# Gated cross-attention followed by mixture-of-experts self-attention with residuals

A Trainium2 kernel in raw Bass, and a series of changes to it. Each change is traced through the code, then its result is given.

`program` runs two blocks one after the other: `cross_attention` writes `x1` and its row statistics `x1_norm`, and `expert_attention` normalises `x1`, attends over eight heads with expert-mixed values, and adds the gated result. In each block the sync, gpsimd, scalar, vector and tensor engines run their own instruction streams, ordered only by counted semaphores. Most matrix operands are kept as a high and a low half; in most of the matmuls `PASSES` combines these in three products. In `expert_attention` a batch is a sequence of numbered steps; `PLAN` places the shared tensor tiles in those steps, `ps_r` gives them three banks in the rotation of `ORDER`, and the loops overlap the end of batch b with the start of batch b + 1. In `cross_attention` the vector engine collects `bn_stats` in `x1_stats`, and `keep_stats` copies them per batch into `all_stats`.

## The inputs

The reference program's inputs, by name, type and shape:

~~~text
x: float32 [8, 512, 512]
ctx_1024: float32 [8, 512, 512]
g_xattn: float32 [1]
g_ffn: float32 [1]
L0_xattn_w_sim: float32 [1536]
L0_xattn_b_sim: float32 [1]
L0_xattn_W_qv: float32 [2048, 512]
L0_xattn_b_qv: float32 [512]
L0_ffn_Wq: float32 [512, 512]
L0_ffn_Wk: float32 [512, 512]
L0_ffn_Ws: float32 [512, 40]
L0_ffn_Wd: float32 [512, 40]
L0_ffn_Wv: float32 [5, 512, 64]
L0_ffn_Wo: float32 [5, 64, 512]
~~~

## The kernel

This version passes the check below. Parts that the changes do not touch are left out, as marked.

~~~python
from contextlib import ExitStack
import concourse.bass as bass
from concourse import mybir
F32 = mybir.dt.float32
F32R = mybir.dt.float32r
I32 = mybir.dt.int32
BF16 = mybir.dt.bfloat16
ALU = mybir.AluOpType
ACT = mybir.ActivationFunctionType
AX_X = mybir.AxisListType.X
P = 128
EPS = 1e-5
PASSES = ((0, 0), (0, 1), (1, 0))
def mean_rstd(dve, part, stats, size, mean, work, rstd, done, count):
    both, diff, var, guess = work[:, 0:2], work[:, 2], work[:, 3], work[:, 4]
    def written(n):
        dve.wait_ge(done, count + n)
    if part == 0:
        by_kind = stats.rearrange("p t k -> p k t")
        dve.tensor_tensor(both, by_kind[:, 1:3], by_kind[:, 4:6], ALU.add).then_inc(done, 1)
        dve.tensor_tensor(diff, by_kind[:, 1], by_kind[:, 4], ALU.subtract).then_inc(done, 1)
    elif part == 1:
# ... lines 23 to 44 left out
ROOT_PARTS = 14
ROOT_STEPS = 17
def cross_attention(nc, x, ctx, ctx_t, g_xattn, w_sim, w_sim_cols, b_sim, w_qv, b_qv, x1, x1_norm):
    B, T, D = x.shape
    NT, ND = T // P, D // P
    assert NT == ND == 4
    with ExitStack() as mem:
        def sb(name, shape, dt=F32):
            return mem.enter_context(nc.sbuf_tensor(name, shape, dt))
        def sem(name):
            return mem.enter_context(nc.semaphore(name))
# ... lines 56 to 104 left out
        ps_s = mem.enter_context(nc.psum_tensor("ps_s", [P, 2, T], F32))
        ps_h = mem.enter_context(nc.psum_tensor("ps_h", [P, 2, T], F32))
        ps_f = mem.enter_context(nc.psum_tensor("ps_f", [P, 2, D], F32))
        ps_t = mem.enter_context(nc.psum_tensor("ps_t", [P, 4, P], F32))
        ps_b = mem.enter_context(nc.psum_tensor("ps_b", [P, T], F32))
# ... lines 110 to 168 left out
        def of(dram, b):
            return dram[bass.ds(b, 1)].rearrange("o p t d -> (o p) t d")
        def cast_hi(act, pair, k, operand):
            return act.activation(pair[:, 0, k, :], operand[:, k, :], ACT.Copy)
        def take_lo(eng, pair, k, operand):
            return eng.tensor_tensor(pair[:, 1, k, :], operand[:, k, :], pair[:, 0, k, :].bitcast(F32), ALU.subtract)
        def stage_loaded(eng, b, t, use):
            eng.wait_ge(slot_loaded[t], b * (3 * 16) + (use + 1) * 16)
# ... lines 177 to 179 left out
        def _(sp):
            def load_x(b, first=False):
                for t in range(NT):
                    if not first:
# ... lines 184 to 192 left out
            def load_residual(b):
                sp.dma_start(x_sb[:], of(x_dram, b)).then_inc(res_loaded, 16)
# ... lines 195 to 229 left out
        def _(pool):
            pool.memset(ident[:], 0.0).then_inc(ident_ready, 1)
            pool.memset(ones[:], 1.0).then_inc(ident_ready, 1)
            pool.wait_ge(ident_ready, 2)
            pool.affine_select(out=ident[:], in_=ident[:], compare_op=ALU.not_equal, fill=1.0, base=0,
                               pattern=[[-1, P]], channel_multiplier=1).then_inc(ident_ready, 1)
            def ctx_lo(b):
                for t in range(NT):
                    pool.wait_ge(c_hi, b * NT + t + 1)
                    take_lo(pool, c_2, t, stage).then_inc(c_lo, 1)
            def rest(b):
                for k in range(ND):
                    pool.wait_ge(et_hi, b * ND + k + 1)
                    take_lo(pool, e_t2, k, e_t).then_inc(et_lo, 1)
                for k in range(ND):
                    pool.wait_ge(eh_hi, b * ND + k + 1)
                    take_lo(pool, eh_t2, k, tmp).then_inc(eh_lo, 1)
                pool.wait_ge(res_loaded, b * 16 + 16)
                pool.wait_ge(bias_ready, 1)
                pool.tensor_tensor(x_sb[:], x_sb[:], bias_row[:].unsqueeze(1).broadcast_to([P, NT, D]),
                                   ALU.add).then_inc(xb_ready, 1)
                for k in range(ND):
                    pool.wait_ge(wec_hi, b * ND + k + 1)
                    take_lo(pool, wec, k, tmp).then_inc(wec_lo, 1)
            ctx_lo(0)
            for n in range(2 * ND):
                pool.wait_ge(w_hi, n + 1)
                take_lo(pool, *((wh, n, wh_raw) if n < ND else (weh, n - ND, weh_raw))).then_inc(w_lo, 1)
            with pool.Fori(0, B - 1) as b:
                rest(b)
                ctx_lo(b + 1)
            rest(B - 1)
# ... lines 262 to 332 left out
        def _(dve):
# ... lines 334 to 341 left out
            def normalise_x(b, t):
                if t == 0:
                    dve.wait_ge(newton, b * ROOT_STEPS + ROOT_STEPS)
                if t >= 2:
                    dve.wait_ge(et_ps, b * NT + t - 1)
                    dve.wait_ge(ew1_ready, b * (NT + 1) + t - 1)
                dve.tensor_scalar(e_sb[:, t % 2, :], stage[:, t, :], mean[:, t:t + 1], rstd[:, t:t + 1],
                                  ALU.subtract, ALU.mult).then_inc(e_ready, 1)
                dve.wait_ge(e_ready, b * NT + t + 1)
                dve.tensor_tensor_reduce(out=junk[:, t % 2, :], in0=e_sb[:, t % 2, :], in1=w1_row[:], scale=1.0,
                                         scalar=0.0, op0=ALU.mult, op1=ALU.add,
                                         accum_out=ew1[:, t:t + 1]).then_inc(ew1_ready, 1)
# ... lines 354 to 365 left out
            def front(b, first):
# ... lines 367 to 382 left out
                if not first:
                    x1_row_stats(b - 1, 1)
            def row_max(b, t):
                dve.wait_ge(s_ready, b * NT + t + 1)
                dve.tensor_reduce(nmax[:, t:t + 1], ps_s[:, t % 2, :], AX_X, ALU.max, negate=True).then_inc(
                    nmax_ready, 1)
            def normalise(b, t):
                dve.wait_ge(a_exp, b * NT + t + 1)
                dve.reciprocal(rden[:, t:t + 1], den[:, t:t + 1]).then_inc(rden_ready, 1)
                dve.wait_ge(rden_ready, b * NT + t + 1)
                dve.tensor_scalar(a_sb[:, t % 2, :], a_sb[:, t % 2, :], rden[:, t:t + 1], None,
                                  ALU.mult).then_inc(a_ready, 1)
            def probs_lo(b, t):
                dve.wait_ge(at_hi, b * NT + t + 1)
                dve.tensor_tensor(a_t2[:, 1, :, t * P:(t + 1) * P], ps_t[:],
                                  a_t2[:, 0, :, t * P:(t + 1) * P].bitcast(F32), ALU.subtract).then_inc(at_lo, 1)
# ... lines 399 to 414 left out
            def attended(b, first, more):
# ... lines 416 to 421 left out
                for k in range(ND):
# ... lines 423 to 426 left out
                    if k == 0:
                        dve.wait_ge(b_pe, b * 4 + 1)
                        dve.tensor_reduce(gmax[:], ps_b[0:1, 0:P], AX_X, ALU.max, negate=True).then_inc(b_dve, 1)
                    elif k == 1:
                        dve.wait_ge(b_pe, b * 4 + 2)
# ... lines 432 to 439 left out
                            root(b + 1, part)
                dve.wait_ge(b_pe, b * 4 + 4)
                for k in range(ND):
                    if k >= 2:
                        dve.wait_ge(hc_ready, b * ND + k - 1)
                    dve.tensor_tensor_reduce(out=junk[:, k % 2, :], in0=e_t[:, k, :], in1=ps_b[:], scale=1.0, scalar=0.0,
                                             op0=ALU.mult, op1=ALU.add, accum_out=hc[:, k:k + 1]).then_inc(hc_ready, 1)
                dve.wait_ge(wraw_loaded, 2 * 16)
                for k in range(ND):
                    dve.wait_ge(hc_ready, b * ND + k + 1)
                    dve.wait_ge(eh_lo, b * ND + k + 1)
                    dve.scalar_tensor_tensor(tmp[:, k, :], wc_raw[:, k, :], hc[:, k:k + 1], we_raw[:, k, :],
                                             ALU.mult, ALU.add).then_inc(wec_ready, 1)
                if not first:
                    keep_stats(b - 1)
                if more:
                    normalise_x(b + 1, 0)
                    normalise_x(b + 1, 1)
                if not first:
                    dve.wait_ge(all_stats_done, b)
            def residual(b, t):
                if t == 0:
                    dve.wait_ge(xb_ready, b + 1)
                dve.wait_ge(feat_ps, b * NT + t + 1)
                dve.scalar_tensor_tensor(x_sb[:, t, :], ps_f[:, t % 2, :], gate[:, 0:1], x_sb[:, t, :],
                                         ALU.mult, ALU.add).then_inc(x1_ready, 1)
            def x1_row_stats(b, t):
                dve.wait_ge(x1_ready, b * NT + t + 1)
                dve.bn_stats(x1_stats[:, t, :], x_sb[:, t, :]).then_inc(x1_stats_done, 1)
            def keep_stats(b):
                dve.wait_ge(x1_stats_done, b * NT + NT)
                dve.tensor_scalar(all_stats[:, bass.ds(b * NT, NT), :], x1_stats[:], 1.0, None,
                                  ALU.mult).then_inc(all_stats_done, 1)
            row_stats(0)
            for part in range(ROOT_PARTS):
                root(0, part)
            dve.wait_ge(const_loaded, 5 * 16)
            normalise_x(0, 0)
            normalise_x(0, 1)
            front(0, True)
            dve.wait_ge(gate_ready, 1)
            dve.tensor_scalar(bias_row[:], bias_row[:], gate[:, 0:1], None, ALU.mult).then_inc(bias_ready, 1)
            softmax(0, True)
            attended(0, True, True)
            with dve.Fori(0, B - 2) as b:
                front(b + 1, False)
                softmax(b + 1, False)
                attended(b + 1, False, True)
            front(B - 1, False)
            softmax(B - 1, False)
            attended(B - 1, False, False)
            for t in range(NT):
                residual(B - 1, t)
            for t in range(NT):
                x1_row_stats(B - 1, t)
            keep_stats(B - 1)
            dve.wait_ge(all_stats_done, B)
            all_rstd = x1_norm[:, 0]
            for part in range(ROOT_PARTS):
# ... lines 499 to 504 left out
        def _(pe):
# ... lines 506 to 521 left out
            def scores(b, t):
# ... lines 523 to 527 left out
                product(ps_s[:, t % 2, :], lambda l, k: es_t2[:, l, k, t * P:(t + 1) * P],
                        lambda r, k: c_t2[:, r, k, :], True, True).then_inc(s_ready, 1)
            def turn_a(b, t):
                pe.wait_ge(a_ready, b * NT + t + 1)
# ... lines 532 to 538 left out
            def attend(b, k):
# ... lines 540 to 544 left out
                product(ps_h[:, k % 2, :], lambda l, j: c_2[:, l, j, k * P:(k + 1) * P],
                        lambda r, j: a_t2[:, r, j, :], True, True).then_inc(ht_ps, 1)
            def row_weights(b, step):
                if step == 0:
                    pe.wait_ge(b_dve, b * 6 + 2)
                    pe.transpose(ps_b[0:1, 0:P], pmax[:], ident[:]).then_inc(b_pe, 1)
                elif step == 1:
                    pe.wait_ge(b_dve, b * 6 + 3)
                    pe.matmul(ps_b[:, 0:1], ones[0:1, :], gmax[:], start=True, stop=True).then_inc(b_pe, 1)
                elif step == 2:
                    pe.wait_ge(bexp_ready, b + 1)
                    pe.matmul(ps_b[:, 0:1], ones[:], bsum[:], start=True, stop=True).then_inc(b_pe, 1)
                else:
                    pe.wait_ge(b_dve, b * 6 + 6)
# ... lines 559 to 562 left out
            def feats(b, t, part):
# ... lines 564 to 575 left out
                else:
                    pe.wait_ge(wec_lo, b * ND + ND)
                    pe.wait_ge(et_lo, b * ND + ND)
                    product(out, lambda l, k: e_t2[:, l, k, cols], lambda r, k: wec[:, r, k, :], False,
                            True).then_inc(feat_ps, 1)
            LAST_FEATS = [(2, 2), (3, 0), (3, 1), (3, 2)]
            def first_feats(b, more):
# ... lines 583 to 610 left out
def expert_attention(nc, x1, x1_norm, g_ffn, wq, wk, w_vsd, wo, out):
    B, T, D = x1.shape
    NT, ND = T // P, D // P
    H, DH = 8, 64
    NV = wo.shape[0]
    E = NV // DH
    NL = H * E
    NX = NV + 2 * NL
    PAIRS = H // 2
    KZ = -(-NV // P)
    SCALE = float(DH) ** -0.5
    assert NT == ND == 4 and 2 * DH == P and w_vsd.shape[1] == NX and wq.shape[1] == D and H * DH == D
    SHARED = KZ * P - NV
    def tile_at(k):
        return min(k * P, NV - P)
    STEPS = H * NT
    LAG = 2
    SPLIT_LAG = LAG + 1
    PV_AT = [NT + LAG + 1, NT + LAG + 2, NT + LAG + 3, NT + LAG + 3]
    SUM_AT = PV_AT[-1] + 1
    TURN_O_AT = SUM_AT + NT + 3
    PAIR = 2 * NT
    PARTS = 2
    VALUE_AT = [5, 12, 18, 23]
    TURN_Z_AT = TURN_O_AT + PAIR * (PAIRS - 1) + 4
    PLAN = {-11: [("turn_y", 0, 0), ("turn_y", 1, 0)], -10: [("turn_y", 2, 0), ("turn_y", 3, 0)]}
    Q_AT = [(-6, -6), (2, 2), (6, 7), (18, 18)]
    K_AT = [(-2, -2), (3, 4), (8, 10), (19, 20)]
    EXPERTS_AT = [-9, -8, -5, -4]
    for p in range(PAIRS):
        PLAN.setdefault(TURN_O_AT + PAIR * p, []).append(("turn_o", p, 0))
        for part in range(PARTS):
            PLAN.setdefault(Q_AT[p][part], []).append(("q", p, part))
            PLAN.setdefault(K_AT[p][part], []).append(("k", p, part))
    for t in range(NT):
        PLAN.setdefault(EXPERTS_AT[t], []).append(("experts", t, 0))
        PLAN.setdefault(TURN_Z_AT + 1 + t, []).append(("result", t, 0))
    PLAN[TURN_Z_AT] = [("turn_z", k, 0) for k in range(KZ)]
    NORMALISE_AT = min(PLAN) - 2
    GATES_AT = EXPERTS_AT[-1] + 1
    CUT = 21
    EARLY = CUT - 2
    assert CUT - STEPS <= min(PLAN) and EARLY - STEPS <= NORMALISE_AT
    assert max(PLAN) < CUT + STEPS and max(PLAN) + 1 < EARLY + STEPS
    RING = 3
    ORDER = []
    for n in range(CUT, CUT + STEPS):
        for what in PLAN.get(n, []) + PLAN.get(n - STEPS, []):
            if what[2] == 0:
                ORDER.append(what[:2])
    assert len(ORDER) % RING == 0 and all(n < CUT for what in ORDER[-RING:] for n in PLAN if what + (0,) in PLAN[n])
    def bank_of(what):
        return ORDER.index(what) % RING
    def ended(n):
        return [what[:2] for what in PLAN.get(n, []) if what[0] not in "qk" or what[2] == PARTS - 1]
    with ExitStack() as mem:
        def sb(name, shape, dt=F32):
            return mem.enter_context(nc.sbuf_tensor(name, shape, dt))
        def sem(name):
            return mem.enter_context(nc.semaphore(name + "_2"))
        ident = sb("ident_2", [P, P])
        gate = sb("gate_2", [P, 1])
# ... lines 673 to 675 left out
        wx2 = sb("wx2", [P, 2, ND, NX], F32R)
        wo2 = sb("wo2", [P, 2, KZ, D], F32R)
        stage = sb("stage_2", [P, NT, D])
        y_t2 = sb("y_t2", [P, 2, ND, T], F32R)
# ... lines 680 to 705 left out
        ps_s = mem.enter_context(nc.psum_tensor("ps_s_2", [P, 2, T], F32))
        ps_p = mem.enter_context(nc.psum_tensor("ps_p_2", [P, 2, NT, P], F32))
        ps_o = mem.enter_context(nc.psum_tensor("ps_o_2", [P, T], F32))
        ps_r = mem.enter_context(nc.psum_tensor("ps_r_2", [P, RING, D], F32))
# ... lines 710 to 767 left out
        WEIGHT_TILES = [(name, k) for name in ("wq", "wk", "wx", "wo") for k in range(KZ if name == "wo" else ND)]
        def of(dram, b):
            return dram[bass.ds(b, 1)].rearrange("o p t d -> (o p) t d")
        def own_rows(name, k):
            return slice(SHARED if (name, k) == ("wo", KZ - 1) else 0, P)
        def weight_tile(name, half, k):
            return weights[name][own_rows(name, k), half, k, :]
        PASS = ([x_res[:, t, :] for t in range(NT)] + [probs[:, i, :] for i in range(2)] +
                [z_tmp[:].rearrange("p t e k -> p (t e k)")[:, i * D:(i + 1) * D] for i in range(2)])
        def passing(name, k):
            turn = WEIGHT_TILES.index((name, k)) % len(PASS)
            return PASS[turn][own_rows(name, k), 0:weights[name].shape[3]]
        def take_weight_lo(eng, name, k):
            eng.wait_ge(w_hi[name], k + 1)
            eng.tensor_tensor(weight_tile(name, 1, k), passing(name, k), weight_tile(name, 0, k).bitcast(F32),
                              ALU.subtract).then_inc(w_lo[name], 1)
        def head_rows(a):
            return slice(a * DH, a * DH + DH)
        COMPARISONS = 2 * (E - 1)
        V_STEPS = 2 * E - 1
        def pair_values(p, half):
            slot = p % 2 * 2
            return v_st[:, slot:slot + 2, :, half, :].rearrange("p a t k -> p t a k")
        Z_STEPS = 2 * H - 1
        def mix_product(eng, done, tiles, b, h):
            p, a = h // 2, h % 2
            zv = z[:, tiles, :].rearrange("p t (e k) -> p t e k", e=E)
            if a == 0:
                eng.wait_ge(attn_ready, b * PAIRS + p + 1)
            eng.wait_ge(coef_ready, b * PAIRS + p + 1)
            if h:
                eng.wait_ge(done, b * Z_STEPS + 2 * h - 1)
# ... lines 800 to 807 left out
        def vector_tiles(p):
            return 1 if p == 1 else 2
        block = mem.enter_context(nc.Block())
        @block.sync
        def _(sp):
            def load_x1(b):
                sp.dma_start(stage[:], of(x1_dram, b)).then_inc(x1_loaded, 16)
            def load_residual(b):
                sp.dma_start(x_res[:], of(x1_dram, b)).then_inc(xres_loaded, 16)
            def spread_q(b, p):
                sp.wait_ge(q_lo, b * PAIRS + p + 1)
                for a in range(2):
                    for half in range(2):
                        sp.dma_start(q_st[head_rows(half), p % 2, a, :, :].bitcast(F32),
                                     q_nat[head_rows(a), :, :].bitcast(F32)).then_inc(q_spread[p % 2], 16)
            def store(b):
                for t in range(NT):
                    sp.wait_ge(out_ready, b * NT + t + 1)
                    sp.dma_start(of(out_dram, b)[:, t, :], x_res[:, t, :]).then_inc(out_stored, 16)
            def steady(b, more):
                spread_q(b, 3)
                spread_q(b + 1, 0)
                if more:
                    sp.wait_ge(yt_ps, b * NT + 2 * NT)
                    load_x1(b + 2)
                spread_q(b + 1, 1)
                spread_q(b + 1, 2)
                store(b)
                sp.wait_ge(out_stored, (b + 1) * NT * 16)
                load_residual(b + 1)
            load_x1(0)
            sources = {"wq": wq, "wk": wk, "wx": w_vsd, "wo": wo}
            for n, (name, k) in enumerate(WEIGHT_TILES):
                if n >= len(PASS):
                    before, i = WEIGHT_TILES[n - len(PASS)]
                    sp.wait_ge(w_lo[before], i + 1)
                into = passing(name, k)
                sp.dma_start(into, sources[name][k * P:k * P + into.shape[0], :]).then_inc(w_loaded[name][k], 16)
            sp.dma_start(gate_raw[:], g_ffn.partition_broadcast(P)).then_inc(gate_loaded, 16)
            sp.wait_ge(w_lo["wx"], NT)
            load_residual(0)
            spread_q(0, 0)
            sp.wait_ge(yt_ps, NT)
            load_x1(1)
            spread_q(0, 1)
            spread_q(0, 2)
            with sp.Fori(0, B - 2) as b:
                steady(b, True)
            steady(B - 2, False)
            spread_q(B - 1, 3)
            store(B - 1)
            sp.wait_ge(out_stored, B * NT * 16)
        @block.gpsimd
        def _(pool):
            pool.memset(ident[:], 0.0).then_inc(cleared, 1)
            pool.memset(beaten[:], 0.0).then_inc(cleared, 1)
            pool.memset(wo2[0:SHARED, :, KZ - 1, :].bitcast(F32), 0.0).then_inc(cleared, 1)
            pool.wait_ge(cleared, 3)
            pool.affine_select(out=ident[:], in_=ident[:], compare_op=ALU.not_equal, fill=1.0, base=0,
                               pattern=[[-1, P]], channel_multiplier=1).then_inc(ident_ready, 1)
            for name, k in WEIGHT_TILES:
                if name in ("wq", "wk"):
                    take_weight_lo(pool, name, k)
            def mix_values(b, p, first=False):
                count = (b * PAIRS + p) * V_STEPS
                if p == 0:
                    pool.wait_ge(pick_ready, b + 1)
                    pool.wait_ge(xv_ready, b * NT + NT)
                if p >= 2 or not first:
                    pool.wait_ge(v_lo, b * PAIRS + p - 1)
                acc = v_acc[:, p % 2]
                shape = [P, NT, 2, DH]
                for e in range(E):
                    pool.tensor_tensor(v_tmp[:] if e else acc, xv[:, :, e, :].unsqueeze(2).broadcast_to(shape),
                                       pick[:, 0, :, 2 * p:2 * p + 2, e].unsqueeze(3).broadcast_to(shape),
                                       ALU.mult).then_inc(v_steps, 1)
                    pool.wait_ge(v_steps, count + 2 * e + (0 if e else 1))
                    if e:
                        pool.tensor_tensor(acc, acc, v_tmp[:], ALU.add).then_inc(v_steps, 1)
                        pool.wait_ge(v_steps, count + 2 * e + 1)
            def mix_pair(b, p):
                for h in (2 * p, 2 * p + 1):
                    mix_product(pool, z_pool, slice(vector_tiles(p), NT), b, h)
                    mix_sum(pool, z_pool, slice(vector_tiles(p), NT), b, h)
            for p in range(3):
                mix_values(0, p, True)
            with pool.Fori(0, B - 1) as b:
                mix_values(b, 3)
                mix_pair(b, 0)
                mix_pair(b, 1)
                mix_values(b + 1, 0)
                mix_pair(b, 2)
                mix_values(b + 1, 1)
                mix_pair(b, 3)
                mix_values(b + 1, 2)
            mix_values(B - 1, 3)
            for p in range(PAIRS):
                mix_pair(B - 1, p)
        @block.scalar
        def _(act):
# ... lines 908 to 911 left out
            act.activation(gate[:], gate_raw[:], ACT.Tanh).then_inc(gate_ready, 1)
            def normalise(b):
                act.wait_ge(norm_ready, b + 1)
                act.wait_ge(x1_loaded, b * 16 + 16)
                for t in (2, 3):
                    act.activation(stage[:, t, :], stage[:, t, :], ACT.Identity, bias=norm[:, 1, t:t + 1],
                                   scale=norm[:, 0, t:t + 1]).then_inc(y_act, 1)
# ... lines 919 to 930 left out
            def value_hi(b, p, first):
                act.wait_ge(v_steps, (b * PAIRS + p + 1) * V_STEPS)
                if p >= 2 or not first:
                    act.wait_ge(o_ps, b * H + 2 * p - 2)
# ... lines 935 to 940 left out
            def part_hi(b, name, n, first):
                ps = ps_r[:, bank_of((name, n)), :]
                if name == "turn_y":
                    act.wait_ge(yt_ps, b * NT + n + 1)
                    if n == 0 and not first:
                        act.wait_ge(k_ps, b * PAIRS)
                    act.activation(y_t2[:, 0, :, n * P:(n + 1) * P], ps.rearrange("p (k t) -> p k t", k=ND),
                                   ACT.Copy).then_inc(yt_hi, 1)
                elif name == "experts":
                    act.wait_ge(ex_ps, b * NT + n + 1)
                    if n == 0 and not first:
                        act.wait_ge(v_steps, b * PAIRS * V_STEPS)
                        act.wait_ge(mask_ready, b)
                    act.activation(logits[:, :, n * H:(n + 1) * H, :],
# ... lines 955 to 958 left out
                elif name == "q":
                    act.wait_ge(q_ps, b * PAIRS + n + 1)
                    if n:
                        act.wait_ge(q_spread[(n - 1) % 2], b * (PAIRS * 32) + ((n - 1) // 2 + 1) * 64)
                    elif not first:
                        act.wait_ge(q_spread[1], b * (PAIRS * 32))
                    act.activation(q_nat[:, 0, :], ps, ACT.Copy, scale=SCALE).then_inc(q_hi, 1)
                elif name == "k":
                    act.wait_ge(k_ps, b * PAIRS + n + 1)
                    for a in range(2):
                        own = head_rows(a)
                        act.activation(k_st[own, n % 2, a, :], ps[own, :], ACT.Copy).then_inc(k_hi, 1)
                elif name == "turn_o":
                    act.wait_ge(to_ps, b * PAIRS + n + 1)
                    if n:
                        act.wait_ge(z_dve, b * Z_STEPS + 4 * n - 1)
# ... lines 975 to 977 left out
                elif name == "turn_z":
                    act.wait_ge(zt_ps, b * KZ + n + 1)
                    act.activation(z_t2[:, 0, n, :], ps, ACT.Copy).then_inc(zt_hi, 1)
            def step(b, n, first=False):
                for h in range(H):
                    if n == NT * h + SUM_AT:
                        out_half(b, h, first)
                if 0 <= n - SPLIT_LAG < STEPS:
                    probs_hi(b, n - SPLIT_LAG, first)
                if 0 <= n < STEPS:
                    scores_exp(b, n, first)
                for name, i in ended(n - 1):
                    if name != "turn_z":
                        part_hi(b, name, i, first)
                if n == TURN_Z_AT:
                    for k in range(KZ):
                        part_hi(b, "turn_z", k, first)
                if n in VALUE_AT:
                    value_hi(b, VALUE_AT.index(n), first)
                if n == NORMALISE_AT:
                    normalise(b)
                if n == GATES_AT:
                    act.wait_ge(logits_ready, b * NT + NT)
                    act.activation(sig[:], logits[:, 0], ACT.Exp, scale=-1.0).then_inc(sig_exp, 1)
            for n in range(EARLY - STEPS, EARLY):
                step(0, n, True)
            with act.Fori(0, B - 1) as b:
                for n in range(EARLY, EARLY + STEPS):
                    step(b, n)
                    step(b + 1, n - STEPS)
            for n in range(EARLY, EARLY + STEPS):
                step(B - 1, n)
        @block.vector
        def _(dve):
            def take_norm(b):
                if not (isinstance(b, int) and b == 0):
                    dve.wait_ge(y_act, b * 2)
                dve.tensor_scalar(norm[:], x1_norm[:, :, bass.ds(b * NT, NT)], 1.0, None, ALU.mult).then_inc(norm_ready, 1)
            def normalise(b):
                dve.wait_ge(norm_ready, b + 1)
                dve.wait_ge(x1_loaded, b * 16 + 16)
                for t in (0, 1):
                    dve.tensor_scalar(stage[:, t, :], stage[:, t, :], norm[:, 0, t:t + 1], norm[:, 1, t:t + 1], ALU.mult,
                                      ALU.add).then_inc(y_dve, 1)
            def row_max(b, n):
                dve.wait_ge(s_ready, b * STEPS + n + 1)
                dve.tensor_reduce(nmax[:, n:n + 1], ps_s[:, n % 2, :], AX_X, ALU.max, negate=True).then_inc(nmax_ready, 1)
            def probs_lo(b, n):
                h, t = n // NT, n % NT
                dve.wait_ge(pt_hi, b * STEPS + n + 1)
                dve.tensor_tensor(pt2[:, h % 2, 1, :, t * P:(t + 1) * P], ps_p[:, n % 2],
                                  pt2[:, h % 2, 0, :, t * P:(t + 1) * P].bitcast(F32), ALU.subtract).then_inc(pt_lo, 1)
            def value_lo(b, p):
                dve.wait_ge(v_hi, b * PAIRS + p + 1)
                dve.tensor_tensor(pair_values(p, 1), v_acc[:, p % 2], pair_values(p, 0).bitcast(F32),
                                  ALU.subtract).then_inc(v_lo, 1)
            def out_sum(b, h, first):
                p, a = h // 2, h % 2
                dve.wait_ge(o_half, b * H + h + 1)
                if a == 0 and (p or not first):
                    dve.wait_ge(to_ps, b * PAIRS + p)
                dve.tensor_tensor(o_t[head_rows(a), :], ps_o[DH:P, :], o_tmp[DH:P, :], ALU.add).then_inc(o_ready, 1)
            def row_sums(b, p):
                dve.wait_ge(p_exp, b * STEPS + PAIR * p + PAIR)
                heads = slice(2 * p, 2 * p + 2)
                dve.reciprocal(rden[:, heads, :], den[:, heads, :]).then_inc(rden_ready, 1)
            def coefficients(b, p):
                heads = slice(2 * p, 2 * p + 2)
                dve.wait_ge(rden_ready, b * PAIRS + p + 1)
                if p == 0:
                    dve.wait_ge(mask_ready, b + 1)
                dve.tensor_tensor(coef[:, heads], pick[:, 1, :, heads, :].rearrange("p t h e -> p h t e"),
                                  rden[:, heads, :].unsqueeze(3).broadcast_to([P, 2, NT, E]),
                                  ALU.mult).then_inc(coef_ready, 1)
            def part_lo(b, name, n):
                ps = ps_r[:, bank_of((name, n)), :]
                if name == "turn_y":
                    cols = slice(n * P, (n + 1) * P)
                    dve.wait_ge(yt_hi, b * NT + n + 1)
                    dve.tensor_tensor(y_t2[:, 1, :, cols], ps.rearrange("p (k t) -> p k t", k=ND),
                                      y_t2[:, 0, :, cols].bitcast(F32), ALU.subtract).then_inc(yt_lo, 1)
                elif name == "q":
                    dve.wait_ge(q_hi, b * PAIRS + n + 1)
                    dve.scalar_tensor_tensor(q_nat[:, 1, :], ps, SCALE, q_nat[:, 0, :].bitcast(F32), ALU.mult,
                                             ALU.subtract).then_inc(q_lo, 1)
                elif name == "k":
                    for a in range(2):
                        own, other = head_rows(a), head_rows(1 - a)
                        dve.wait_ge(k_hi, b * H + 2 * n + a + 1)
                        dve.tensor_tensor(k_st[other, n % 2, a, :], ps[own, :], k_st[own, n % 2, a, :].bitcast(F32),
                                          ALU.subtract).then_inc(k_lo, 1)
                elif name == "turn_z":
                    dve.wait_ge(zt_hi, b * KZ + n + 1)
                    dve.tensor_tensor(z_t2[:, 1, n, :], ps, z_t2[:, 0, n, :].bitcast(F32),
                                      ALU.subtract).then_inc(zt_lo, 1)
                elif name == "result":
                    if n == 0:
                        dve.wait_ge(xres_loaded, b * 16 + 16)
                        dve.wait_ge(gate_ready, 1)
                    dve.wait_ge(res_ps, b * NT + n + 1)
                    dve.scalar_tensor_tensor(x_res[:, n, :], ps, gate[:, 0:1], x_res[:, n, :],
                                             ALU.mult, ALU.add).then_inc(out_ready, 1)
            def compare(b, experts):
                dve.wait_ge(logits_ready, b * NT + NT)
                flat = logits[:].rearrange("p s g e -> p (s g) e")
                groups = 2 * NT * H
                for k in experts:
                    for others, before in ((slice(k + 1, E), ALU.is_gt), (slice(0, k), ALU.is_ge)):
                        if others.stop > others.start:
                            dve.tensor_tensor(beaten[:, :, k, others], flat[:, :, others],
                                              flat[:, :, k:k + 1].broadcast_to([P, groups, others.stop - others.start]),
                                              before).then_inc(compared, 1)
            def count_better(b):
                dve.wait_ge(sig_exp, b + 1)
                dve.tensor_scalar(sig[:], sig[:], 1.0, None, ALU.add).then_inc(gates, 1)
                dve.wait_ge(compared, (b + 1) * COMPARISONS)
                dve.tensor_reduce(rank, beaten[:], AX_X, ALU.add).then_inc(gates, 1)
            def route_values(b, first):
                dve.wait_ge(gates, b * 3 + 1)
                dve.reciprocal(sig[:], sig[:]).then_inc(gates, 1)
                if not first:
                    dve.wait_ge(v_steps, b * PAIRS * V_STEPS)
                dve.wait_ge(gates, b * 3 + 3)
                dve.scalar_tensor_tensor(pick[:, 0].rearrange("p t h e -> p (t h) e"), rank[:, 0:NT * H], 1.5, sig[:],
                                         ALU.is_lt, ALU.mult).then_inc(pick_ready, 1)
            def route_out(b, first):
                if not first:
                    dve.wait_ge(coef_ready, b * PAIRS)
                dve.tensor_scalar(pick[:, 1].rearrange("p t h e -> p (t h) e"), rank[:, NT * H:], 1.5, None,
                                  ALU.is_lt).then_inc(mask_ready, 1)
            def step(b, n, first=False):
                if 0 <= n < STEPS:
                    row_max(b, n)
                spread(b, n, 0)
                if n == NORMALISE_AT:
                    take_norm(b)
                if 0 <= n - SPLIT_LAG < STEPS:
                    probs_lo(b, n - SPLIT_LAG)
                for h in range(H):
                    if n == NT * h + SUM_AT:
                        out_sum(b, h, first)
                spread(b, n, 1)
                for p in range(PAIRS):
                    if ("q", p) in ended(n - 1 if p == 0 else n - 2):
                        part_lo(b, "q", p)
                if n == TURN_Z_AT:
                    for k in range(KZ):
                        part_lo(b, "turn_z", k)
                if n - 1 in VALUE_AT:
                    value_lo(b, VALUE_AT.index(n - 1))
                for name, i in ended(n - 1):
                    if name in ("turn_y", "k", "result"):
                        part_lo(b, name, i)
                if n == GATES_AT:
                    compare(b, range(0, E // 2))
                if n == GATES_AT + 1:
                    compare(b, range(E // 2, E))
                if n == -1:
                    count_better(b)
                if n == 0:
                    route_values(b, first)
                    route_out(b, first)
                if n == NORMALISE_AT:
                    normalise(b)
                spread(b, n, 2)
            def spread(b, n, place):
                for p in range(PAIRS):
                    at = PAIR * p + TURN_O_AT
                    if (n, place) == (PAIR * p + PAIR, 0):
                        row_sums(b, p)
                    if (n, place) == (PAIR * p + PAIR, 2):
                        coefficients(b, p)
                    for (step_at, place_at), mix, h in zip(MIX_LAST if p == PAIRS - 1 else MIX_PLACES,
                                                           (mix_product, mix_sum) * 2, (0, 0, 1, 1)):
                        if (n, place) == (at + step_at, place_at):
                            mix(dve, z_dve, slice(0, vector_tiles(p)), b, 2 * p + h)
            MIX_PLACES = [(2, 0), (2, 2), (3, 1), (4, 0)]
            MIX_LAST = [(1, 2), (2, 0), (2, 2), (3, 0)]
            dve.wait_ge(cleared, 3)
            for n in range(EARLY - STEPS, EARLY):
                step(0, n, True)
                if n == NORMALISE_AT:
                    for name, k in WEIGHT_TILES:
                        if name in ("wx", "wo"):
                            take_weight_lo(dve, name, k)
            with dve.Fori(0, B - 1) as b:
                for n in range(EARLY, EARLY + STEPS):
                    step(b, n)
                    step(b + 1, n - STEPS)
            for n in range(EARLY, EARLY + STEPS):
                step(B - 1, n)
        @block.tensor
        def _(pe):
            pe.wait_ge(ident_ready, 1)
            def wait_read(b, what):
                name, n = what
                if name == "turn_y":
                    pe.wait_ge(yt_lo, b * NT + n + 1)
                elif name == "experts":
                    pe.wait_ge(logits_ready, b * NT + n + 1)
                    pe.wait_ge(xv_ready, b * NT + n + 1)
                elif name == "q":
                    pe.wait_ge(q_lo, b * PAIRS + n + 1)
                elif name == "k":
                    pe.wait_ge(k_lo, b * H + 2 * n + 2)
                elif name == "turn_o":
                    pe.wait_ge(attn_ready, b * PAIRS + n + 1)
                elif name == "turn_z":
                    pe.wait_ge(zt_lo, b * KZ + n + 1)
                else:
                    pe.wait_ge(out_ready, b * NT + n + 1)
            AHEAD = {what[:2] for n in PLAN if n < CUT for what in PLAN[n]}
            def wait_bank(b, what, first, last):
                place = ORDER.index(what) - RING
                while True:
# ... lines 1193 to 1200 left out
            def shared_part(b, name, n, part, first, last):
# ... lines 1202 to 1204 left out
                if name == "turn_y":
                    pe.wait_ge(*((y_dve, b * 2 + n + 1) if n < 2 else (y_act, b * 2 + n - 1)))
                    for k in range(ND):
                        end = pe.transpose(ps[:, k * P:(k + 1) * P], stage[:, n, k * P:(k + 1) * P], ident[:])
                    end.then_inc(yt_ps, 1)
                elif name in "qk":
# ... lines 1211 to 1221 left out
                    if part == PARTS - 1:
                        end.then_inc(q_ps if name == "q" else k_ps, 1)
                elif name == "experts":
                    pe.wait_ge(yt_lo, b * NT + n + 1)
# ... lines 1226 to 1244 left out
                else:
                    if n == 0:
                        pe.wait_ge(zt_lo, b * KZ + KZ)
                        pe.wait_ge(w_lo["wo"], KZ)
                    every = [(k, l, r) for k in range(KZ) for l, r in PASSES]
                    for m, (k, l, r) in enumerate(every):
# ... lines 1251 to 1253 left out
            def scores(b, n, first):
                h, t = n // NT, n % NT
                slot, a = h // 2 % 2, h % 2
                if n % PAIR == 0:
                    pe.wait_ge(q_spread[slot], b * (PAIRS * 32) + (h // 4 + 1) * 64)
                    pe.wait_ge(k_lo, b * H + h + 2)
                if n >= 2 or not first:
# ... lines 1261 to 1272 left out
            def values(b, h, k, first):
                if k == 0:
                    pe.wait_ge(pt_lo, b * STEPS + NT * h + NT)
                    pe.wait_ge(v_lo, b * PAIRS + h // 2 + 1)
                    if h or not first:
                        pe.wait_ge(o_ready, b * H + h)
# ... lines 1279 to 1281 left out
                if k == NT - 1:
                    end.then_inc(o_ps, 1)
            def step(b, n, first=False, last=False):
                if 0 <= n < STEPS:
                    scores(b, n, first)
                if 0 <= n - LAG < STEPS:
                    turn_probs(b, n - LAG, first)
                for h in range(H):
                    for k in range(NT):
                        if n == NT * h + PV_AT[k]:
                            values(b, h, k, first)
                for name, i, part in PLAN.get(n, []):
                    shared_part(b, name, i, part, first, last)
# ... lines 1295 to 1302 left out
def program(nc, x, ctx, ctx_t, g_xattn, g_ffn, w_sim, w_sim_cols, b_sim, w_qv, b_qv, wq, wk, w_vsd, wo, x1, out):
    B, T, _ = x.shape
    with nc.sbuf_tensor("x1_norm", [P, 2, B * T // P], F32) as x1_norm:
        cross_attention(nc, x, ctx, ctx_t, g_xattn, w_sim, w_sim_cols, b_sim, w_qv, b_qv, x1, x1_norm)
        expert_attention(nc, x1, x1_norm, g_ffn, wq, wk, w_vsd, wo, out)
def kernel(x, ctx_1024, g_xattn, g_ffn, L0_xattn_w_sim, L0_xattn_b_sim, L0_xattn_W_qv, L0_xattn_b_qv,
# ... lines 1309 to 1314 left out
    D = x.shape[2]
# ... lines 1316 to 1334 left out
    for name, a in arrays.items():
        a = np.ascontiguousarray(a)
        feed[f"in_{name}"] = a
        args[name] = nc.dram_tensor(f"in_{name}", a.shape, mybir.dt.from_np(a.dtype), kind="ExternalInput").ap()
    out = nc.dram_tensor("out_dram", x.shape, F32, kind="ExternalOutput").ap()
    x1 = nc.dram_tensor("x1_dram", x.shape, F32, kind="Internal").ap()
# ... lines 1341 to 1344 left out
~~~

## The check

Each version is built for the chip and then run in the instruction-level simulator with its race detector on. The run must end, and the outputs must be finite and agree with the reference within bounds. A version can fail by a data race (a PSUM bank conflict among them), a semaphore race, a deadlock, NaN or inf, wrong values, a read of memory that it has not written, or a refusal by the build. The simulator fills memory that was never written with NaN and refuses most reads of bytes that still belong to an earlier tile.

## Change 1, to the kernel above

~~~diff
--- before.py
+++ after.py
@@ -464,6 +464,8 @@
                 dve.scalar_tensor_tensor(x_sb[:, t, :], ps_f[:, t % 2, :], gate[:, 0:1], x_sb[:, t, :],
                                          ALU.mult, ALU.add).then_inc(x1_ready, 1)
             def x1_row_stats(b, t):
+                if t == 0 and not (isinstance(b, int) and b == 0):
+                    dve.wait_ge(all_stats_done, b)
                 dve.wait_ge(x1_ready, b * NT + t + 1)
                 dve.bn_stats(x1_stats[:, t, :], x_sb[:, t, :]).then_inc(x1_stats_done, 1)
             def keep_stats(b):
@@ -632,26 +634,22 @@
     PAIR = 2 * NT
     PARTS = 2
     VALUE_AT = [5, 12, 18, 23]
+    GATES_AT = -5
     TURN_Z_AT = TURN_O_AT + PAIR * (PAIRS - 1) + 4
     PLAN = {-11: [("turn_y", 0, 0), ("turn_y", 1, 0)], -10: [("turn_y", 2, 0), ("turn_y", 3, 0)]}
-    Q_AT = [(-6, -6), (2, 2), (6, 7), (18, 18)]
-    K_AT = [(-2, -2), (3, 4), (8, 10), (19, 20)]
-    EXPERTS_AT = [-9, -8, -5, -4]
-    for p in range(PAIRS):
-        PLAN.setdefault(TURN_O_AT + PAIR * p, []).append(("turn_o", p, 0))
+    for p, (q_at, k_at) in enumerate([(-5, -3), (2, 4), (7, 9), (17, 19)]):
         for part in range(PARTS):
-            PLAN.setdefault(Q_AT[p][part], []).append(("q", p, part))
-            PLAN.setdefault(K_AT[p][part], []).append(("k", p, part))
+            PLAN.setdefault(q_at + part, []).append(("q", p, part))
+            PLAN.setdefault(k_at + part, []).append(("k", p, part))
+        PLAN.setdefault(TURN_O_AT + PAIR * p, []).insert(0, ("turn_o", p, 0))
     for t in range(NT):
-        PLAN.setdefault(EXPERTS_AT[t], []).append(("experts", t, 0))
-        PLAN.setdefault(TURN_Z_AT + 1 + t, []).append(("result", t, 0))
+        PLAN.setdefault(-9 + t, []).append(("experts", t, 0))
+    for t, n in enumerate([1, 2, 2, 3]):
+        PLAN.setdefault(TURN_Z_AT + n, []).append(("result", t, 0))
     PLAN[TURN_Z_AT] = [("turn_z", k, 0) for k in range(KZ)]
-    NORMALISE_AT = min(PLAN) - 2
-    GATES_AT = EXPERTS_AT[-1] + 1
+    NORMALISE_AT = min(PLAN)
     CUT = 21
-    EARLY = CUT - 2
-    assert CUT - STEPS <= min(PLAN) and EARLY - STEPS <= NORMALISE_AT
-    assert max(PLAN) < CUT + STEPS and max(PLAN) + 1 < EARLY + STEPS
+    assert min(PLAN) >= CUT - STEPS and max(PLAN) < CUT + STEPS
     RING = 3
     ORDER = []
     for n in range(CUT, CUT + STEPS):
@@ -999,13 +997,13 @@
                 if n == GATES_AT:
                     act.wait_ge(logits_ready, b * NT + NT)
                     act.activation(sig[:], logits[:, 0], ACT.Exp, scale=-1.0).then_inc(sig_exp, 1)
-            for n in range(EARLY - STEPS, EARLY):
+            for n in range(CUT - STEPS, CUT):
                 step(0, n, True)
             with act.Fori(0, B - 1) as b:
-                for n in range(EARLY, EARLY + STEPS):
+                for n in range(CUT, CUT + STEPS):
                     step(b, n)
                     step(b + 1, n - STEPS)
-            for n in range(EARLY, EARLY + STEPS):
+            for n in range(CUT, CUT + STEPS):
                 step(B - 1, n)
         @block.vector
         def _(dve):
@@ -1117,9 +1115,9 @@
                     if n == NT * h + SUM_AT:
                         out_sum(b, h, first)
                 spread(b, n, 1)
-                for p in range(PAIRS):
-                    if ("q", p) in ended(n - 1 if p == 0 else n - 2):
-                        part_lo(b, "q", p)
+                for name, i in ended(n - 2):
+                    if name == "q":
+                        part_lo(b, name, i)
                 if n == TURN_Z_AT:
                     for k in range(KZ):
                         part_lo(b, "turn_z", k)
@@ -1128,9 +1126,9 @@
                 for name, i in ended(n - 1):
                     if name in ("turn_y", "k", "result"):
                         part_lo(b, name, i)
-                if n == GATES_AT:
+                if n == GATES_AT + 1:
                     compare(b, range(0, E // 2))
-                if n == GATES_AT + 1:
+                if n == GATES_AT + 2:
                     compare(b, range(E // 2, E))
                 if n == -1:
                     count_better(b)
@@ -1154,17 +1152,17 @@
             MIX_PLACES = [(2, 0), (2, 2), (3, 1), (4, 0)]
             MIX_LAST = [(1, 2), (2, 0), (2, 2), (3, 0)]
             dve.wait_ge(cleared, 3)
-            for n in range(EARLY - STEPS, EARLY):
+            for n in range(CUT - STEPS, CUT):
                 step(0, n, True)
                 if n == NORMALISE_AT:
                     for name, k in WEIGHT_TILES:
                         if name in ("wx", "wo"):
                             take_weight_lo(dve, name, k)
             with dve.Fori(0, B - 1) as b:
-                for n in range(EARLY, EARLY + STEPS):
+                for n in range(CUT, CUT + STEPS):
                     step(b, n)
                     step(b + 1, n - STEPS)
-            for n in range(EARLY, EARLY + STEPS):
+            for n in range(CUT, CUT + STEPS):
                 step(B - 1, n)
         @block.tensor
         def _(pe):
~~~

The change adds a wait on `all_stats_done` to `x1_row_stats`, re-times `PLAN`, `NORMALISE_AT` and `GATES_AT`, and runs the scalar and vector loops from `CUT` instead of `EARLY`. Two things are to be checked: whether each `ps_r` bank's release comes from a step that does not itself depend on the tile waiting for that bank, and whether `normalise` at `min(PLAN)` supplies `y_dve` and `y_act` before `turn_y` needs them.

`ORDER` has four entries each of turn_y, experts, q, k, turn_o and result plus `KZ` of turn_z, as many as the old plan gives, and it ends in turn_o 0, q 3 and k 3 at steps 17, 17 and 19, below `CUT`. So its assert holds. A tile takes the bank of the tile three places before it. k 3 ends at 20, is split at 21, and turn_y 2 takes its bank at 22; result 0 of step 46 is added at 47, and result 3 takes its bank at 48. The closest pair is turn_y 3 at -10 behind turn_y 0 at -11: `ended(n - 1)` puts that split in vector step -10, where it waits for `yt_hi` of turn_y 0, not for turn_y 3.

`NORMALISE_AT` is -11, and both prologues run -11 to 20, the loops 21 to 52. Each `normalise` gives two counts per batch; turn_y 0 and 1 wait for `y_dve` 1 and 2, turn_y 2 and 3 for `y_act` 1 and 2. `take_norm` needs the earlier batch's `y_act`, and `load_x1(b + 2)` needs turn_y of batch b + 1. None of these waits needs its own batch's turn_y. The wait added to `x1_row_stats` asks for the count that `attended(b)` has already waited for, or for 0 in batch 0.

Verdict: it passes the check.

Result: the version passed the check.

## Change 2, to the kernel above

~~~diff
--- before.py
+++ after.py
@@ -455,8 +455,6 @@
                 if more:
                     normalise_x(b + 1, 0)
                     normalise_x(b + 1, 1)
-                if not first:
-                    dve.wait_ge(all_stats_done, b)
             def residual(b, t):
                 if t == 0:
                     dve.wait_ge(xb_ready, b + 1)
@@ -464,6 +462,8 @@
                 dve.scalar_tensor_tensor(x_sb[:, t, :], ps_f[:, t % 2, :], gate[:, 0:1], x_sb[:, t, :],
                                          ALU.mult, ALU.add).then_inc(x1_ready, 1)
             def x1_row_stats(b, t):
+                if t == 0 and not (isinstance(b, int) and b == 0):
+                    dve.wait_ge(all_stats_done, b)
                 dve.wait_ge(x1_ready, b * NT + t + 1)
                 dve.bn_stats(x1_stats[:, t, :], x_sb[:, t, :]).then_inc(x1_stats_done, 1)
             def keep_stats(b):
@@ -1154,7 +1154,7 @@
             MIX_PLACES = [(2, 0), (2, 2), (3, 1), (4, 0)]
             MIX_LAST = [(1, 2), (2, 0), (2, 2), (3, 0)]
             dve.wait_ge(cleared, 3)
-            for n in range(EARLY - STEPS, EARLY):
+            for n in range(CUT - STEPS, CUT):
                 step(0, n, True)
                 if n == NORMALISE_AT:
                     for name, k in WEIGHT_TILES:
~~~

The change moves the wait on `all_stats_done` from the end of `attended` into `x1_row_stats`, and starts the vector prologue of `expert_attention` at `CUT - STEPS` instead of `EARLY - STEPS`. Two things are to be checked: whether `x1_stats` is rewritten only after `keep_stats` has read it, and whether the vector prologue issues every step of batch 0 that other engines wait for, `NORMALISE_AT` included.

`keep_stats(b - 1)` is issued in `attended(b)` and is the b-th increment of `all_stats_done`. `x1_row_stats(b, 0)` waits for count b, and for batch 0 the count is 0, so that order holds and can be reached.

`min(PLAN)` is -11, so `NORMALISE_AT` is -13. With `CUT` 21 and `STEPS` 32 the vector prologue runs n from -11 to 20. `step(0, -13)` is never issued, and with it go `take_norm(0)`, `normalise(0)` and every `take_weight_lo` of wx and wo.

The scalar prologue still begins at -13, where `normalise(0)` waits for `norm_ready` 1; the count is 0. The vector engine reaches n = -10, and `part_lo(0, "turn_y", 0)` waits for `yt_hi` 1, which the scalar engine gives in its step -10, behind its blocked step -13. The next `take_norm` is in the vector loop, behind that wait. turn_y 0 lacks `y_dve` 1 too, and `sp.wait_ge(w_lo["wx"], NT)` sees 0 of 4. Steps 19 and 20 of batch 0 would also be issued twice, but the vector queue stops at -10 first.

Verdict: it deadlocks.

Result: the version deadlocked.

~~~text
DeadlockException: Deadlock detected!
simulate(): machine quiescent with 41 timeline(s) still parked — deadlock:
  core 0 I-2006: parked on SemWait { wait: SyncWait { sync_type: semaphore, id: 185, ant_name: Some("wx_lo_2"), wait_mode: sem_ge_imm, wait_value: Some(4), wait_reg: None }, receive_overhead_ns: 0 }
  core 0 I-2183: parked on SemWait { wait: SyncWait { sync_type: semaphore, id: 199, ant_name: Some("pick_ready_2"), wait_mode: sem_ge_imm, wait_value: Some(1), wait_reg: None }, receive_overhead_ns: 8 }
  core 0 I-2594: parked on SemWait { wait: SyncWait { sync_type: semaphore, id: 187, ant_name: Some("norm_ready_2"), wait_mode: sem_ge_imm, wait_value: Some(1), wait_reg: None }, receive_overhead_ns: 4 }
[cut]
~~~

## Change 3, on top of change 1

~~~diff
--- before.py
+++ after.py
@@ -455,8 +455,6 @@
                 if more:
                     normalise_x(b + 1, 0)
                     normalise_x(b + 1, 1)
-                if not first:
-                    dve.wait_ge(all_stats_done, b)
             def residual(b, t):
                 if t == 0:
                     dve.wait_ge(xb_ready, b + 1)
~~~

The change removes the wait on `all_stats_done` at the end of `attended`, leaving the one in `x1_row_stats` for `t == 0` and the one before the final statistics. Two things are to be checked: whether every `bn_stats` into `x1_stats` is ordered after the preceding batch's `keep_stats` read, and whether all of `all_stats` is written before the closing code reads it.

`keep_stats(b - 1)` stands in `attended(b)`, right behind the four writes of `tmp` that raise `wec_ready`. Each `bn_stats` of batch b waits for `x1_ready`, raised by `residual(b, t)` after `feat_ps`; the product behind `feat_ps` waits for `wec_lo` at `b * ND + ND`, which Pool makes from that `tmp`. So `residual(b, t)` follows `keep_stats(b - 1)` in the vector queue. The Trainium skill's page "PSUM — Partial Sum Buffer" states that the VectorE queue is strict FIFO and that an increment attached to an engine instruction fires on completion. All four tiles are therefore rewritten after the read. Tile 0 also waits for `all_stats_done` at b, the count which `keep_stats(b - 1)` itself gives.

Each `keep_stats(b)` writes its own `NT` entries of `all_stats` and adds one. `attended(1)` to `attended(B - 1)` issue it for batches 0 to B - 2, and the closing code for B - 1: B increments in all. `dve.wait_ge(all_stats_done, B)` needs every one of them and stands ahead of the closing statistics.

Verdict: it passes the check.

Result: the version passed the check.

## Change 4, to the kernel above

~~~diff
--- before.py
+++ after.py
@@ -464,6 +464,8 @@
                 dve.scalar_tensor_tensor(x_sb[:, t, :], ps_f[:, t % 2, :], gate[:, 0:1], x_sb[:, t, :],
                                          ALU.mult, ALU.add).then_inc(x1_ready, 1)
             def x1_row_stats(b, t):
+                if t == 0 and not (isinstance(b, int) and b == 0):
+                    dve.wait_ge(all_stats_done, b)
                 dve.wait_ge(x1_ready, b * NT + t + 1)
                 dve.bn_stats(x1_stats[:, t, :], x_sb[:, t, :]).then_inc(x1_stats_done, 1)
             def keep_stats(b):
@@ -1105,41 +1107,41 @@
                     dve.wait_ge(coef_ready, b * PAIRS)
                 dve.tensor_scalar(pick[:, 1].rearrange("p t h e -> p (t h) e"), rank[:, NT * H:], 1.5, None,
                                   ALU.is_lt).then_inc(mask_ready, 1)
-            def step(b, n, first=False):
-                if 0 <= n < STEPS:
-                    row_max(b, n)
-                spread(b, n, 0)
-                if n == NORMALISE_AT:
-                    take_norm(b)
-                if 0 <= n - SPLIT_LAG < STEPS:
-                    probs_lo(b, n - SPLIT_LAG)
-                for h in range(H):
-                    if n == NT * h + SUM_AT:
-                        out_sum(b, h, first)
-                spread(b, n, 1)
-                for p in range(PAIRS):
-                    if ("q", p) in ended(n - 1 if p == 0 else n - 2):
-                        part_lo(b, "q", p)
-                if n == TURN_Z_AT:
-                    for k in range(KZ):
-                        part_lo(b, "turn_z", k)
-                if n - 1 in VALUE_AT:
-                    value_lo(b, VALUE_AT.index(n - 1))
-                for name, i in ended(n - 1):
-                    if name in ("turn_y", "k", "result"):
-                        part_lo(b, name, i)
-                if n == GATES_AT:
-                    compare(b, range(0, E // 2))
-                if n == GATES_AT + 1:
-                    compare(b, range(E // 2, E))
-                if n == -1:
-                    count_better(b)
-                if n == 0:
-                    route_values(b, first)
-                    route_out(b, first)
-                if n == NORMALISE_AT:
-                    normalise(b)
-                spread(b, n, 2)
+            def step(b, n, part, first=False):
+                spread(b, n, part)
+                if part == 0:
+                    if n == NORMALISE_AT:
+                        take_norm(b)
+                    if 0 <= n - SPLIT_LAG < STEPS:
+                        probs_lo(b, n - SPLIT_LAG)
+                    for h in range(H):
+                        if n == NT * h + SUM_AT:
+                            out_sum(b, h, first)
+                elif part == 1:
+                    for p in range(PAIRS):
+                        for what in "qk":
+                            if (what, p) in ended(n - 1 if p == 0 else n - 2):
+                                part_lo(b, what, p)
+                    if n == TURN_Z_AT:
+                        for k in range(KZ):
+                            part_lo(b, "turn_z", k)
+                    if n - 1 in VALUE_AT:
+                        value_lo(b, VALUE_AT.index(n - 1))
+                    for name, i in ended(n - 1):
+                        if name in ("turn_y", "result"):
+                            part_lo(b, name, i)
+                    if n == GATES_AT:
+                        compare(b, range(0, E // 2))
+                    if n == GATES_AT + 1:
+                        compare(b, range(E // 2, E))
+                    if n == -1:
+                        count_better(b)
+                    if n == 0:
+                        route_values(b, first)
+                    if n == 1:
+                        route_out(b, first)
+                    if n == NORMALISE_AT:
+                        normalise(b)
             def spread(b, n, place):
                 for p in range(PAIRS):
                     at = PAIR * p + TURN_O_AT
@@ -1155,17 +1157,25 @@
             MIX_LAST = [(1, 2), (2, 0), (2, 2), (3, 0)]
             dve.wait_ge(cleared, 3)
             for n in range(EARLY - STEPS, EARLY):
-                step(0, n, True)
+                if n >= 0:
+                    row_max(0, n)
+                for part in range(3):
+                    step(0, n, part, True)
                 if n == NORMALISE_AT:
                     for name, k in WEIGHT_TILES:
                         if name in ("wx", "wo"):
                             take_weight_lo(dve, name, k)
             with dve.Fori(0, B - 1) as b:
                 for n in range(EARLY, EARLY + STEPS):
-                    step(b, n)
-                    step(b + 1, n - STEPS)
+                    row_max(*((b, n) if n < STEPS else (b + 1, n - STEPS)))
+                    for part in range(3):
+                        step(b, n, part)
+                        step(b + 1, n - STEPS, part)
             for n in range(EARLY, EARLY + STEPS):
-                step(B - 1, n)
+                if n < STEPS:
+                    row_max(B - 1, n)
+                for part in range(3):
+                    step(B - 1, n, part)
         @block.tensor
         def _(pe):
             pe.wait_ge(ident_ready, 1)
~~~

The change adds a wait on `all_stats_done` to `x1_row_stats`, and splits the vector `step` into three parts that alternate between two batches, with `row_max` first and some `k` splits and `route_out` a step later. Two things are to be checked: whether `row_max` of the next batch waits only for scores that need no later vector work, and whether `k_lo` and `mask_ready` still arrive in time for their waiters.

`row_max(b + 1, m)` now opens vector step n = m + 32, so batch b's tensor work of step n may stand ahead of its scores. That work is: probabilities of steps 30 and 31; the last values of head 6 at 32 and 33, whose printed waits were met at 31; head 7's values at 35 to 37, needing `pt_lo` 32 from vector step 34 and `o_ready` from `out_sum` at 34; turn_o at 33 and 41; turn_z at 45; results at 46 to 49, needing `zt_lo` from step 45. The last vector part of `z` is in step 44, by `MIX_LAST`. Of the three banks turn_z takes, k 2's is freed last: it ends at 42 and is split at 44. Nothing there needs vector step n or later.

k tiles end at -2, 4, 10 and 20 and are split at -1, 6, 12 and 22; scores wait for `k_lo` at 0, 8, 16 and 24. k 3's bank goes to the next batch's turn_y 2 in tensor step 22, behind the scores of 22, which are the last tensor work that the split at 22 needs.

`route_out(b)` waits for `coef_ready` at `b * PAIRS`. Its last increment, `coefficients(b - 1, 3)`, is at (32, 2), part 2 of batch b's step 0. `route_out` runs in part 1 of step 1, behind it. `coefficients(b, 0)` needs `mask_ready` at step 8, and the next batch's experts at 24.

Verdict: it passes the check.

Result: the version passed the check.

## Change 5, on top of change 4

~~~diff
--- before.py
+++ after.py
@@ -455,16 +455,14 @@
                 if more:
                     normalise_x(b + 1, 0)
                     normalise_x(b + 1, 1)
-                if not first:
-                    dve.wait_ge(all_stats_done, b)
             def residual(b, t):
                 if t == 0:
                     dve.wait_ge(xb_ready, b + 1)
                 dve.wait_ge(feat_ps, b * NT + t + 1)
                 dve.scalar_tensor_tensor(x_sb[:, t, :], ps_f[:, t % 2, :], gate[:, 0:1], x_sb[:, t, :],
                                          ALU.mult, ALU.add).then_inc(x1_ready, 1)
-            def x1_row_stats(b, t):
-                if t == 0 and not (isinstance(b, int) and b == 0):
+            def x1_row_stats(b, t, first=False):
+                if t == 0 and not first:
                     dve.wait_ge(all_stats_done, b)
                 dve.wait_ge(x1_ready, b * NT + t + 1)
                 dve.bn_stats(x1_stats[:, t, :], x_sb[:, t, :]).then_inc(x1_stats_done, 1)
~~~

The change removes the wait on `all_stats_done` at the end of `attended` and makes the wait in `x1_row_stats` depend on a new `first` argument, false by default. Two things are to be checked: whether the wait for `t == 0` orders all rewrites of `x1_stats` after the `keep_stats` read of the preceding batch, and whether its count can be reached at every call, batch 0 included.

`keep_stats(b - 1)` follows the four `tmp` writes of `attended(b)`. `residual(b, t)` waits for `feat_ps`, whose product waits for `wec_lo` at `b * ND + ND`, made by Pool from that `tmp`; so every `residual(b, t)` lies behind `keep_stats(b - 1)` in the vector queue. Each `bn_stats` waits for the `x1_ready` that `residual(b, t)` raises. By the Trainium skill's page "PSUM — Partial Sum Buffer" that queue is strict FIFO and an attached increment marks completion, so all four rewrites follow the read of `x1_stats`. For `t == 0` the wait on `all_stats_done` names that read's own increment as well.

The printed calls, `x1_row_stats(b - 1, 1)` and `x1_row_stats(B - 1, t)`, pass no `first`, so the default governs and tile 0 waits for count b. For batch 0 the count is 0, which a fresh semaphore meets. For a later batch, `keep_stats` has been issued for batches 0 to b - 1, b increments, the last in `attended(b)`, ahead of `residual(b, t)`. The wait thus never needs a vector instruction behind itself.

Verdict: it passes the check.

Result: the version passed the check.
